# A change to a kernel

A Trainium2 kernel in raw Bass. Each change is traced through the code before it is run; then its result is given, and at the end why.

## The inputs

From the reference program:

~~~python
kernel_name = 'mk_sandwich_d2_jaxref_r8_11ab31'
~~~

The reference program's inputs, by name, type and shape:

~~~text
L0_attn_resid: float32 [1, 1024, 512]
L0_attn_Wq: float32 [512, 512]
L0_attn_Wk: float32 [512, 128]
L0_attn_Wv: float32 [512, 128]
L0_attn_Wo: float32 [512, 512]
L0_ffn_qweight_gu: uint32 [64, 2752]
L0_ffn_qzeros_gu: uint32 [4, 344]
L0_ffn_scales_gu: float32 [4, 2752]
L0_ffn_g_idx_gu: int32 [512]
L0_ffn_qweight_down: uint32 [172, 512]
L0_ffn_qzeros_down: uint32 [10, 64]
L0_ffn_scales_down: float32 [10, 512]
L0_ffn_g_idx_down: int32 [1376]
L1_attn_w_q: float32 [512, 4096]
L1_attn_w_k: float32 [512, 1024]
L1_attn_w_v: float32 [512, 1024]
L1_attn_w_o: float32 [4096, 512]
L1_ffn_W_base: float32 [512, 512]
L1_ffn_b_base: float32 [512]
L1_ffn_W_router: float32 [8, 512]
L1_ffn_lora_A: float32 [8, 16, 512]
L1_ffn_lora_B: float32 [8, 512, 16]
~~~

## The kernel

This version passes the check below. Parts that the changes do not touch are left out, as marked.

~~~python
from contextlib import ExitStack, contextmanager
import concourse.bass as bass
import concourse.mybir as mybir
F32 = mybir.dt.float32
F32R = mybir.dt.float32r
I32 = mybir.dt.int32
U32 = mybir.dt.uint32
ALU = mybir.AluOpType
ACT = mybir.ActivationFunctionType
AX = mybir.AxisListType
P = 128
T = 1024
D = 512
KT = D // P
TB = T // P
HALF = 512
# ... lines 17 to 23 left out
INTER = 1376
NIBBLES = 8
GU_GROUPS = 4
DN_GROUPS = INTER // 128
FT = -(-INTER // P)
# ... lines 29 to 32 left out
class Core:
    def __init__(self, nc, ctx):
        self.nc, self.own = nc, []
        self.banks = [ctx.enter_context(nc.psum_tensor(f"bank{i}", [P, HALF], F32)) for i in range(4)]
        self.slots = [ctx.enter_context(nc.psum_tensor(f"slot{i}", [P, 2 * HALF], F32)) for i in range(2)]
    def sem(self, name):
        handle = self.nc.alloc_semaphore(name=name)
        self.own.append(handle)
        return handle
    @contextmanager
    def stage(self, name):
        before, self.own = self.own, []
# ... lines 45 to 51 left out
    ident, mask, eps, ones = tensors
# ... lines 53 to 65 left out
def seam(core, name, consts, acc, xh, xl, x_src, x_dst, residual, last, ahead=(), on_pool=None):
    nc = core.nc
    ident, mask, eps, ones = consts
    src = x_src.rearrange("(b p) d -> p b d", p=P)
    dst = x_dst.rearrange("(b p) d -> p b d", p=P) if x_dst is not None else None
    with core.stage(name) as sb:
        x_in = sb("x_in", [P, TB, D]) if residual else acc
        xn = sb("xn", [P, TB, D])
        stats = [sb(f"stats{i}", [P, TB, 6]) for i in range(2)]
        mv = [sb(f"mv{i}", [P, TB, 2]) for i in range(2)]
        std = [sb(f"std{i}", [P, TB]) for i in range(2)]
        rstd = [sb(f"rstd{i}", [P, TB]) for i in range(2)]
        shift = sb("shift", [P, TB])
        x_loaded = [core.sem(f"{name}_x_loaded{h}") for h in range(2)]
        stored = core.sem(f"{name}_stored")
# ... lines 81 to 84 left out
        x_new = core.sem(f"{name}_x_new")
        x_new_dve = core.sem(f"{name}_x_new_dve")
        shifted = core.sem(f"{name}_shifted")
        xn_ready = core.sem(f"{name}_xn_ready")
# ... lines 89 to 93 left out
        with nc.Block() as block:
# ... lines 95 to 139 left out
                def statistics(i, h, ready):
                    blocks = range(h * hb, (h + 1) * hb)
                    for b in blocks:
                        ready(b)
                        dve.bn_stats(stats[i][:, b, :], acc[:, b, :]).then_inc(stat, 1)
                    for n, b in enumerate(blocks):
                        dve.wait_ge(stat, count[0] + n + 1)
                        dve.bn_aggr(mv[i][:, b, :], stats[i][:, b, :]).then_inc(stat, 1)
                    count[0] += 2 * hb
                def root(i, h, n):
                    dve.wait_ge(std_ready, n)
                    dve.reciprocal(rstd[i][:, h * hb:(h + 1) * hb], std[i][:, h * hb:(h + 1) * hb]).then_inc(stat, 1)
                    count[0] += 1
                    dve.wait_ge(stat, count[0])
# ... lines 154 to 185 left out
            def _(pe):
                if last:
                    return
                for n in range(2 * KT):
# ... lines 190 to 192 left out
                    for b in range(hb):
                        pe.wait_ge(xn_ready, h * hb + b + 1)
                        t = pe.transpose(core.banks[n % 4][:, b * P:(b + 1) * P], xn[:, h * hb + b, k * P:(k + 1) * P],
                                         ident[:, :])
# ... lines 197 to 208 stand in the diff
        self.std = [small(i, 2) for i in range(2)]
        self.rstd = [small(i, 3) for i in range(2)]
        self.shift = [small(i, 4) for i in range(2)]
        sem = lambda n: core.sem(f"{name}_{n}")
        self.x_loaded = [sem(f"x_loaded{i}") for i in range(self.RING)]
        self.stored = [sem(f"stored{i}") for i in range(self.RING)]
        self.summed = [sem(f"summed{i}") for i in range(2)]
        self.spread = [sem(f"spread{i}") for i in range(2)]
# ... lines 217 to 246 stand in the diff
    def scalar(self, act, s):
# ... lines 248 to 255 stand in the diff
        if 0 <= b < TB:
# ... lines 257 to 269 stand in the diff
        dve.bn_aggr(self.mv[i][:, b, :], self.stats[i][:, b, :]).then_inc(self.spread[i], 1)
# ... lines 271 to 276 stand in the diff
    def vector(self, dve, s):
        last = self.turned_to is None
        if s < TB:
# ... lines 280 to 307 stand in the diff
            pe.wait_ge(self.lo, b - 1)
        for k in range(KT):
# ... lines 310 to 313 left out
        mm = pe.matmul(out, w, m, start=start and n == 0, stop=stop and n == len(pairs) - 1)
# ... lines 315 to 317 left out
class Layer0Weights:
    NW = 2 * D + 3 * P
    SW = D + 2 * P
    def __init__(self, raw, cos, sin, io):
        self.raw, self.cos, self.sin = raw, cos, sin
# ... lines 323 to 332 left out
def project_layer0(core, consts, xh, xl, weights, q_scr, k_scr, v32, k_stack, q_first):
    nc = core.nc
    ident, mask, eps, ones = consts
    raw, cos, sin, NW, SW = weights.raw, weights.cos, weights.sin, weights.NW, weights.SW
    QK = D // P + 1
    with core.stage("p0") as sb:
        wh = sb("wh", [P, KT, NW], F32R)
        wl = sb("wl", [P, KT, NW], F32R)
# ... lines 341 to 346 left out
        w_hi = core.sem("p0_w_hi")
# ... lines 348 to 546 left out
    tiles = [it for it in pe if it[0] == "S"]
# ... lines 548 to 550 left out
    home, after, users, at = [], [], [None] * 4, 0
# ... lines 552 to 565 left out
    ident, mask, eps, ones = consts
    UNITS, RING, PT, QBUFS = 2 * KV, RING0, PT0, 3
# ... lines 568 to 581 left out
        low = [sb(f"low{i}", [P, GH, 4]) for i in range(LEAD0 + 1)]
        mm = [sb(f"mm{i}", [P, P]) for i in range(2)]
# ... lines 584 to 590 left out
        zeros_set = core.sem("a0_zeros_set")
# ... lines 592 to 753 left out
def attention(core, name, layer, consts, acc, xh, xl, io):
    nc = core.nc
    ident, mask, eps, ones = consts
# ... lines 757 to 817 left out
    with core.stage(name) as sb:
# ... lines 819 to 821 left out
        low = sb("low", [P, NB, 4])
# ... lines 823 to 827 left out
        wo_h = sb("wo_h", [P, AJ, D], F32R)
        wo_l = sb("wo_l", [P, AJ, D], F32R)
# ... lines 830 to 841 left out
            k_stack = sb("k_stack", [DQ, KV, T], F32R)
# ... lines 843 to 856 left out
        w_hi = core.sem(f"{name}_w_hi")
# ... lines 858 to 869 left out
        acc_zero = core.sem(f"{name}_acc_zero")
# ... lines 871 to 881 left out
        read = lambda g, n: g * N + (N0 + n + 1 + 2)
# ... lines 883 to 904 left out
        with nc.Block() as block:
# ... lines 906 to 911 left out
                def load(g, what, j):
                    if what == "kv":
                        sp.wait_ge(kv_split, g + (j + 1))
                        for s, w in enumerate((io["wk"], io["wv"])):
                            sp.dma_start(wkv_raw[:, :, s * P:(s + 1) * P],
                                         w.rearrange("(k p) n -> p k n", p=P)[:, :, bass.ds(g * P + j * P, P)]).then_inc(kv_loaded, 16)
                    elif what == "q":
                        sp.wait_ge(q_split, g * GH + (j + 1))
                        sp.dma_start(wq_raw[:, j % 2, :, :], io["wq"].rearrange("(k p) n -> p k n", p=P)
                                     [:, :, bass.ds(g * (GH * P) + j * P, P)]).then_inc(q_loaded[j % 2], 16)
                    else:
                        sp.wait_ge(wo_split, g * GH + (j + 1))
                        sp.dma_start(wo_raw[:, j % 2, :],
                                     io["wo"][bass.ds(g * (GH * P) + j * P, P), :]).then_inc(wo_loaded[j % 2], 16)
# ... lines 926 to 1045 left out
                def high(g, n, count, dst, scale):
                    act.wait_ge(slot_full, full(g, n))
                    act.activation(dst, slot_of(n)[:, :], ACT.Copy, scale=scale).then_inc(hi_done, 1)
# ... lines 1049 to 1200 left out
            def _(pe):
# ... lines 1202 to 1319 left out
                    item(0, place_start, it)
# ... lines 1321 to 1329 stand in the diff
    def spread_rows(src, out, rows, cols):
        sp.dma_start(out, src.unsqueeze(1).to_broadcast([rows // NIBBLES, NIBBLES, cols])).then_inc(sem, 16)
    for k in range(KT):
        for s in range(2):
# ... lines 1334 to 1340 stand in the diff
    with core.stage("s1") as sb:
        at_h, at_l = sb("at_h", [P, KT, T], F32R), sb("at_l", [P, KT, T], F32R)
        at_banks = [core.slots[n // 2][:, n % 2 * HALF:(n % 2 + 1) * HALF] for n in range(4)]
        out_bank = lambda b: core.banks[b % 2]
        hot_gu, zero_gu, hot_dn, sel_gu, sel_dn = (tables[n] for n in ("hot_gu", "zero_gu", "hot_dn", "sel_gu", "sel_dn"))
        shift, raw, nibble = tables["shift"], tables["raw"], tables["nibble"]
# ... lines 1347 to 1357 stand in the diff
        zq_loaded, scale_loaded, raw_loaded = core.sem("s1_zq_loaded"), core.sem("s1_scale_loaded"), core.sem("s1_raw_loaded")
        sel_zero, hots_zero = core.sem("s1_sel_zero"), core.sem("s1_hots_zero")
        id_step, hots_set, hots_turned, hot_copied = (core.sem(f"s1_{n}") for n in ("id_step", "hots_set", "hots_turned", "hot_copied"))
# ... lines 1361 to 1377 stand in the diff
                sp.dma_start(shift[:, :], io["shift"]).then_inc(group_loaded, 16)
# ... lines 1379 to 1381 left out
                sp.dma_start(ids[32 + FT - 1:32 + FT, 0:F_LAST],
                             io["idx_dn"][(FT - 1) * P:INTER].rearrange("(a p) -> a p", a=1)).then_inc(ids_loaded, 16)
# ... lines 1384 to 1392 stand in the diff
                pool.memset(sel_dn[:, :].bitcast(F32), 0.0).then_inc(sel_zero, 1)
                pool.memset(zero_gu[0:64, :].bitcast(F32), 0.0).then_inc(sel_zero, 1)
# ... lines 1395 to 1398 left out
                pool.wait_ge(scale_lo, 1)
# ... lines 1400 to 1407 stand in the diff
                    act.wait_ge(at_turned, n + 1)
                    k, cols = n % KT, slice(n // KT * HALF, (n // KT + 1) * HALF)
                    act.activation(at_h[:, k, cols], at_banks[n % 4], ACT.Copy).then_inc(at_hi, 1)
# ... lines 1411 to 1413 left out
                act.wait_ge(sel_zero, 3)
                act.activation(sel_dn[0:GROUPS, :], scale_dn, ACT.Copy).then_inc(scale_hi, 1)
# ... lines 1416 to 1430 stand in the diff
            def _(dve):
                def low(n):
# ... lines 1433 to 1481 stand in the diff
                    k, h = n % KT, n // KT
                    if n >= 4:
                        pe.wait_ge(at_lo, n - 3)
# ... lines 1485 to 1494 stand in the diff
                project(0)
# ... lines 1496 to 1500 left out
                for b in range(TB):
                    if b < len(HOT_BANKS):
                        if b == 0:
# ... lines 1504 to 1514 stand in the diff
    CHUNKS = 3
    with core.stage("f0") as sb:
        hot_tile = sb("hot_tile", [P, 2, P], F32R)
        hot_gu, zero_gu, hot_dn, sel_gu, sel_dn = (tables[n] for n in ("hot_gu", "zero_gu", "hot_dn", "sel_gu", "sel_dn"))
# ... lines 1519 to 1530 stand in the diff
            "selected",
            "diff_done",
# ... lines 1533 to 1542 left out
        ADDED = 8 + 8 * (FT - 1)
        ahead_loaded = core.sem("f0_ahead_loaded")
        way = Seam(core, "s2", consts, x_src, x_dst, lambda b: acc[:, b, :], lambda eng, b: eng.wait_ge(S["added"], ADDED + b + 1),
                   Seam.tiles(sb), (xh, xl), (core.banks[2], core.banks[3]))
# ... lines 1547 to 1565 left out
        with nc.Block() as block:
            @block.sync
            def _(sp):
# ... lines 1569 to 1578 left out
                way.sync(sp)
                sp.wait_ge(ahead_loaded, 16 * len(ahead))
# ... lines 1581 to 1587 stand in the diff
                    pool.sem_inc(S["own_pool"], 1)
                    pool.tensor_tensor(l, flat(weight[:, (par + c) % 2, :], c, F), h.bitcast(F32),
                                       ALU.subtract).then_inc(S["w_lo"], 1)
                def body(f, par, F, F_next):
                    for h in range(2):
# ... lines 1593 to 1596 left out
                        pool.sem_inc(S["own_pool"], 1)
                        pool.tensor_tensor(hl[0:F, cols], hid[0:F, h, :], hh[0:F, cols].bitcast(F32),
# ... lines 1599 to 1606 stand in the diff
            @block.scalar
            def _(act):
                def hot(f, par, F):
                    act.wait_ge(S["selected"], f * CHUNKS)
                    act.activation(hot_tile[:, par, 0:F], hot_dn[:, bass.ds(f * P, F)].bitcast(F32), ACT.Copy).then_inc(S["hot_copied"], 1)
                def high(f, par, c, F):
                    h, l = parts(par, c, F)
                    act.wait_ge(S["weight_done"], f * CHUNKS + (c + 1))
                    act.activation(h, flat(weight[:, (par + c) % 2, :], c, F), ACT.Copy).then_inc(S["w_hi"], 1)
                def body(f, par, F, F_next):
                    for h in range(2):
# ... lines 1618 to 1625 left out
                        act.wait_ge(S["dn"], f * 8 + (4 * h + 4))
# ... lines 1627 to 1644 stand in the diff
                        dve.tensor_scalar(nibble[:, par, :], raw[:, par, :], shift[:, 0:1], 15, ALU.logical_shift_right,
                                          ALU.bitwise_and).then_inc(S["unpacked"], 1)
# ... lines 1647 to 1652 left out
                def weights(f, par, c, F):
                    n = (par + c) % 2
                    begin = first_tile(f)
                    dve.wait_ge(S["selected"], f * CHUNKS + (c + 1 + CHUNKS))
                    dve.wait_ge(S["unpacked"], f + (2 if F == P else 3))
                    if not begin or c:
                        dve.wait_ge(S["weight_done"], f * CHUNKS + c)
                    dve.tensor_tensor(flat(diff[:, n, :], c, F), chunk(nibble, par, c, F), flat(zero_bank, c, F),
                                      ALU.subtract).then_inc(S["diff_done"], 1)
                    dve.wait_ge(S["diff_done"], f * CHUNKS + (c + 1))
                    if not begin or c == 2:
                        dve.wait_ge(S["w_lo"], f * CHUNKS + (c - 1))
                    dve.tensor_tensor(flat(weight[:, n, :], c, F), flat(diff[:, n, :], c, F), flat(scale_bank, c, F),
                                      ALU.mult).then_inc(S["weight_done"], 1)
# ... lines 1667 to 1674 left out
                def body(f, par, F, F_next):
                    if F_next:
                        unpack(f + 1, 1 - par, F_next)
                    for h in range(2):
# ... lines 1679 to 1681 left out
                        if h == 0 and not first_tile(f):
                            for b in range(4, 8):
                                add(f - 1, b)
                    if F_next:
# ... lines 1686 to 1701 stand in the diff
                        pe.wait_ge(S["weight_done"], f * CHUNKS + c)
                    if c == 2:
                        pe.wait_ge(S["hot_copied"], f + 1)
                        hot = hot_tile[:, par, 0:F]
                        pe.matmul(zero_bank[0:F, :], hot[64:64 + GD, :], sel_dn[64:64 + GD, :], start=True, stop=True)
                        mm = pe.matmul(scale_bank[0:F, :], hot[0:32 + GD, :], sel_dn[0:32 + GD, :], start=True, stop=True)
                    else:
                        pe.sem_inc(S["own_pe"], 1)
                        for i in range(2):
                            hot = hot_gu[:, (2 * c + i) * P:(2 * c + i + 1) * P]
                            cols = bass.ds(f * P, F)
                            zo, so = (b[:, i * 2 * P:(i + 1) * 2 * P].rearrange("p (s n) -> p s n", s=2)[:, :, 0:F]
                                      for b in (zero_bank, scale_bank))
                            pe.matmul(zo, zero_gu[0:64 + GD, (2 * c + i) * P:(2 * c + i + 1) * P], sel_gu[0:64 + GD, :, cols], start=True, stop=True)
                            mm = pe.matmul(so, hot[0:32 + GD, :], sel_gu[0:32 + GD, :, cols], start=True, stop=True)
                    mm.then_inc(S["selected"], 1)
# ... lines 1718 to 1726 left out
                def body(f, par, F, F_next):
# ... lines 1728 to 1741 left out
                            down(f - 1, 1 - par, 1, P)
# ... lines 1743 to 1750 stand in the diff
                    way.tensor(pe, b)
# ... lines 1752 to 1757 left out
         "before": sb("m_before", [P, EXPERTS, EXPERTS])}
# ... lines 1759 to 1765 left out
def lora_mixture(core, consts, acc, xh, xl, inputs):
    nc = core.nc
    ident, mask, eps, ones = consts
    ER = EXPERTS * RANK
    with core.stage("m") as sb:
        wb, la, wr, lb, bias, before = (inputs[n] for n in ("wb", "la", "wr", "lb", "bias", "before"))
        NW = D + ER + EXPERTS
# ... lines 1773 to 1835 left out
                def step(ins):
                    steps[0] += 1
                    ins.then_inc(r, 1)
                    dve.wait_ge(r, steps[0])
# ... lines 1840 to 1925 left out
def program(nc, io, out):
    with ExitStack() as ctx, ExitStack() as ctx_w:
        core = Core(nc, ctx)
        sb = lambda n, shape, dt=F32: ctx.enter_context(nc.sbuf_tensor(n, shape, dt))
        ident, mask, eps, ones = sb("ident", [P, P]), sb("mask", [P, T]), sb("eps", [P, 1]), sb("ones", [P, P])
        consts = (ident, mask, eps, ones)
        acc = sb("acc", [P, TB, D])
# ... lines 1933 to 1938 stand in the diff
                nc.sbuf_tensor("q_first", [P, 2, GH, HALF], F32R) as q_first:
            with nc.sbuf_tensor("xh0", [P, KT, T], F32R) as xh, nc.sbuf_tensor("xl0", [P, KT, T], F32R) as xl:
                with nc.sbuf_tensor("w0", [P, KT, Layer0Weights.NW], F32) as raw, nc.sbuf_tensor("cos", [P, T], F32) as cos, \
                        nc.sbuf_tensor("sin", [P, T], F32) as sin:
                    weights = Layer0Weights(raw, cos, sin, io)
# ... lines 1944 to 1959 stand in the diff
            ahead = [(wkv_raw[:, :, i * P:(i + 1) * P], io[f"L1_attn_w_{w}"].rearrange("(k p) n -> p k n", p=P)[:, :, 0:P])
# ... lines 1961 to 1999 left out
def kernel(**inputs):
# ... lines 2001 to 2006 left out
    fed = {f"in_{name}": a for name, a in arrays.items()}
    io = {name: nc.dram_tensor(f"in_{name}", a.shape, mybir.dt.from_np(a.dtype), kind="ExternalInput").ap()
# ... lines 2009 to 2013 left out
~~~

## The check

Each version is built for the chip and then run in the instruction-level simulator with its race detector on. The run must end, and the outputs must be finite and agree with the reference within bounds. A version can fail by a data race, a semaphore race, a deadlock, NaN or inf, wrong values, a read of memory that it has not written, or a refusal by the build. The simulator fills memory that was never written with NaN and refuses most reads of bytes that still belong to an earlier tile.

## Change 1, to the kernel above

~~~diff
--- before.py
+++ after.py
@@ -197,12 +197,13 @@
                     t.then_inc(turned, 1)
 class Seam:
     RING = 4
+    STEPS = TB + 3
     def __init__(self, core, name, consts, x_src, x_dst, out, ready, tiles, turned_to=None, turn_banks=None):
         self.ident, _, self.eps, _ = consts
         self.src = x_src.rearrange("(b p) d -> b p d", p=P)
         self.dst = x_dst.rearrange("(b p) d -> b p d", p=P)
         self.out, self.ready, self.turn_banks, self.turned_to = out, ready, turn_banks, turned_to
-        self.x_in, self.x_new, self.xn, self.small = tiles
+        self.x, self.y, self.xn, self.small = tiles
         small = lambda n, i: self.small[:, n * TB * 6 + i * TB:n * TB * 6 + (i + 1) * TB]
         self.stats = [self.small[:, 2 * TB * 6 + i * TB * 6:2 * TB * 6 + (i + 1) * TB * 6].rearrange("p (b s) -> p b s", s=6) for i in range(2)]
         self.mv = [self.small[:, i * TB * 6:i * TB * 6 + 2 * TB].rearrange("p (b s) -> p b s", s=2) for i in range(2)]
@@ -217,30 +218,32 @@
         self.rooted = [sem(f"rooted{i}") for i in range(2)]
         self.inverted = [sem(f"inverted{i}") for i in range(2)]
         self.shifted = [sem(f"shifted{i}") for i in range(2)]
-        self.normed, self.x_ready, self.xn_ready = sem("normed"), sem("x_ready"), sem("xn_ready")
+        self.y_ready, self.x_ready, self.xn_ready = sem("y_ready"), sem("x_ready"), sem("xn_ready")
         self.turned, self.hi, self.lo = sem("turned"), sem("hi"), sem("lo")
     SMALL = 4 * TB * 6
     @staticmethod
     def tiles(sb):
-        return (sb("x_in", [P, Seam.RING, D])[:, :, :], sb("x_new", [P, Seam.RING, D])[:, :, :],
+        return (sb("x", [P, Seam.RING, D])[:, :, :], sb("y", [P, Seam.RING, D])[:, :, :],
                 sb("xn", [P, 2, D])[:, :, :], sb("small", [P, Seam.SMALL])[:, :])
     def load(self, sp, b):
+        r = b % self.RING
         if b >= self.RING:
-            sp.wait_ge(self.x_ready, b - self.RING + 1)
-        sp.dma_start(self.x_in[:, b % self.RING, :], self.src[b]).then_inc(self.x_loaded[b % self.RING], 16)
+            sp.wait_ge(self.stored[r], 16 * (b // self.RING))
+        sp.dma_start(self.x[:, r, :], self.src[b]).then_inc(self.x_loaded[r], 16)
     def sync(self, sp):
         for b in range(TB):
-            if b + self.RING < TB:
-                self.load(sp, b + self.RING)
             sp.wait_ge(self.x_ready, b + 1)
-            sp.dma_start(self.dst[b], self.x_new[:, b % self.RING, :]).then_inc(self.stored[b % self.RING], 16)
+            sp.dma_start(self.dst[b], self.x[:, b % self.RING, :]).then_inc(self.stored[b % self.RING], 16)
+            if b and b - 1 + self.RING < TB:
+                self.load(sp, b - 1 + self.RING)
         for i in range(self.RING):
             sp.wait_ge(self.stored[i], 16 * (TB // self.RING))
     def gpsimd(self, pool, b):
         r = b % self.RING
-        pool.wait_ge(self.x_loaded[r], 16 * (b // self.RING + 1))
-        pool.wait_ge(self.normed, b + 1)
-        pool.tensor_tensor(self.x_new[:, r, :], self.x_new[:, r, :], self.x_in[:, r, :], ALU.add).then_inc(self.x_ready, 1)
+        pool.wait_ge(self.y_ready, b + 1)
+        pool.wait_ge(self.shifted[0], b + 1)
+        pool.tensor_tensor(self.x[:, r, :], self.y[:, r, :], self.shift[0][:, b:b + 1].to_broadcast([P, D]),
+                           ALU.add).then_inc(self.x_ready, 1)
     def root(self, act, i, b):
         act.wait_ge(self.spread[i], b + 1)
         act.activation(self.std[i][:, b:b + 1], self.mv[i][:, b, 1:2], ACT.Sqrt, bias=self.eps[:, 0:1]).then_inc(self.rooted[i], 1)
@@ -248,8 +251,6 @@
         last = self.turned_to is None
         if s < TB:
             self.root(act, 0, s)
-        if not last and 0 <= s - 1 < TB:
-            self.root(act, 1, s - 1)
         if last:
             return
         b = s - 1
@@ -257,13 +258,15 @@
             act.wait_ge(self.shifted[1], b + 1)
             if b >= 2:
                 act.wait_ge(self.turned, b - 1)
-            act.activation(self.xn[:, b % 2, :], self.x_new[:, b % self.RING, :], ACT.Identity, scale=self.rstd[1][:, b:b + 1],
+            act.activation(self.xn[:, b % 2, :], self.y[:, b % self.RING, :], ACT.Identity, scale=self.rstd[1][:, b:b + 1],
                            bias=self.shift[1][:, b:b + 1]).then_inc(self.xn_ready, 1)
         b = s - 2
         if 0 <= b < TB:
             act.wait_ge(self.turned, b + 1)
             act.activation(self.turned_to[0][:, :, b * P:(b + 1) * P], self.turn_banks[b % 2][:, :].rearrange("p (k t) -> p k t", k=KT),
                            ACT.Copy).then_inc(self.hi, 1)
+        if s < TB:
+            self.root(act, 1, s)
     def statistics(self, dve, i, b, x):
         dve.bn_stats(self.stats[i][:, b, :], x).then_inc(self.summed[i], 1)
         dve.wait_ge(self.summed[i], b + 1)
@@ -271,6 +274,7 @@
     def inverse(self, dve, i, b):
         dve.wait_ge(self.rooted[i], b + 1)
         dve.reciprocal(self.rstd[i][:, b:b + 1], self.std[i][:, b:b + 1]).then_inc(self.inverted[i], 1)
+    def shift_of(self, dve, i, b):
         dve.wait_ge(self.inverted[i], b + 1)
         dve.scalar_tensor_tensor(self.shift[i][:, b:b + 1], self.mv[i][:, b, 0:1], -1.0, self.rstd[i][:, b:b + 1],
                                  ALU.mult, ALU.mult).then_inc(self.shifted[i], 1)
@@ -280,28 +284,29 @@
             self.ready(dve, s)
             self.statistics(dve, 0, s, self.out(s))
         if not last and 0 <= s - 1 < TB:
-            dve.wait_ge(self.x_ready, s)
-            self.statistics(dve, 1, s - 1, self.x_new[:, (s - 1) % self.RING, :])
-        if s < TB:
-            dve.wait_ge(self.rooted[0], s + 1)
-            dve.reciprocal(self.rstd[0][:, s:s + 1], self.std[0][:, s:s + 1]).then_inc(self.inverted[0], 1)
-            dve.wait_ge(self.inverted[0], s + 1)
-            if s >= self.RING:
-                dve.wait_ge(self.stored[s % self.RING], 16 * (s // self.RING))
-                if not last:
-                    dve.wait_ge(self.xn_ready, s - self.RING + 1)
-            dve.tensor_scalar(self.x_new[:, s % self.RING, :], self.out(s), self.mv[0][:, s, 0:1], self.rstd[0][:, s:s + 1],
-                              ALU.subtract, ALU.mult).then_inc(self.normed, 1)
-        if last:
-            return
-        if 0 <= s - 1 < TB:
             self.inverse(dve, 1, s - 1)
-        b = s - 2
-        if 0 <= b < TB:
+            self.shift_of(dve, 1, s - 1)
+        b = s - 3
+        if not last and 0 <= b < TB:
             dve.wait_ge(self.hi, b + 1)
             cols = slice(b * P, (b + 1) * P)
             dve.tensor_tensor(self.turned_to[1][:, :, cols], self.turn_banks[b % 2][:, :].rearrange("p (k t) -> p k t", k=KT),
                               self.turned_to[0][:, :, cols].bitcast(F32), ALU.subtract).then_inc(self.lo, 1)
+        if s < TB:
+            r = s % self.RING
+            self.inverse(dve, 0, s)
+            dve.wait_ge(self.x_loaded[r], 16 * (s // self.RING + 1))
+            if s >= self.RING:
+                dve.wait_ge(self.x_ready, s - self.RING + 1)
+                if not last:
+                    dve.wait_ge(self.xn_ready, s - self.RING + 1)
+            dve.wait_ge(self.inverted[0], s + 1)
+            dve.scalar_tensor_tensor(self.y[:, r, :], self.out(s), self.rstd[0][:, s:s + 1], self.x[:, r, :],
+                                     ALU.mult, ALU.add).then_inc(self.y_ready, 1)
+            self.shift_of(dve, 0, s)
+            if not last:
+                dve.wait_ge(self.y_ready, s + 1)
+                self.statistics(dve, 1, s, self.y[:, r, :])
     def tensor(self, pe, b):
         pe.wait_ge(self.xn_ready, b + 1)
         if b >= 2:
@@ -1321,9 +1326,13 @@
                 for u in range(2):
                     unit(0, place_start, True, u)
                 turns(pe, turn)
+ZERO_GU = GU_GROUPS * NIBBLES
+ZERO_ROWS = ZERO_GU + DN_GROUPS * NIBBLES
 def swiglu_tables(sb):
     return {"hot_gu": sb("f0_hot_gu", [P, D], F32R), "zero_gu": sb("f0_zero_gu", [P, D], F32R), "hot_dn": sb("f0_hot_dn", [P, FT * P], F32R),
             "sel_gu": sb("f0_sel_gu", [P, 2, INTER], F32R), "sel_dn": sb("f0_sel_dn", [P, D], F32R),
+            "wh": sb("f0_wh", [P, 2, KT, 2, P], F32R), "wl": sb("f0_wl", [P, 2, KT, 2, P], F32R),
+            "dh": sb("f0_dh", [P, 2, D], F32R), "dl": sb("f0_dl", [P, 2, D], F32R),
             "shift": sb("f0_shift", [P, 1], U32),
             "raw": sb("f0_raw", [P, 2, 3 * HALF], U32), "nibble": sb("f0_nibble", [P, 2, 3 * HALF], U32)}
 def load_nibbles(sp, io, raw, par, f, F, sem):
@@ -1334,7 +1343,7 @@
             spread_rows(io["qgu"][k * 16:(k + 1) * 16, bass.ds(f * P + s * INTER, F)],
                         raw[:, par, (2 * k + s) * P:(2 * k + s) * P + F], P, F)
     spread_rows(io["qdn"][bass.ds(f * (P // NIBBLES), F // NIBBLES), :], raw[0:F, par, 2 * HALF:3 * HALF], F, D)
-def finish_layer0(core, consts, xh, xl, ctxn, wo_h, wo_l, x_src, x_dst, tables, io):
+def finish_layer0(core, consts, xh, xl, ctxn, wo_h, wo_l, x_src, x_dst, tables, io, zeros_scr):
     nc = core.nc
     ident, mask, eps, ones = consts
     GROUPS, TILES = DN_GROUPS, KT + FT
@@ -1347,11 +1356,18 @@
         ids, idf, wrap = sb("ids", [HALF // 8, P], I32), sb("idf", [HALF // 8, P]), sb("wrap", [HALF // 8, P])
         id_of = sb("id_of", [P, TILES])
         group = sb("group", [P, GROUPS])
-        hots = sb("hots", [P, TILES, P])
+        HOT = 80
+        hots = nibble[:, 1, 0:TILES * HOT].bitcast(F32).rearrange("p (t r) -> p t r", r=HOT)
+        spare = raw[:, 1, :].bitcast(F32)
+        x_tile, y_tile = sb("x", [P, Seam.RING, D]), sb("y", [P, Seam.RING, D])
         pack = sb("pack", [P, 2 * INTER + D])
+        diff, weight = pack[:, 0:HALF], pack[:, HALF:3 * HALF].rearrange("p (i n) -> p i n", i=2)
         scale_gu, scale_dn = pack[0:GU_GROUPS, 0:2 * INTER], pack[0:GROUPS, 2 * INTER:2 * INTER + D]
-        bits_gu, bits_dn = pack[64:64 + GU_GROUPS, 0:2 * INTER].bitcast(U32), pack[96:96 + GROUPS, 0:D].bitcast(U32)
-        zq_gu, zq_dn = sb("zq_gu", [P, 2 * INTER // NIBBLES], U32), sb("zq_dn", [P, D // NIBBLES], U32)
+        words, dn_words, per_row = INTER * 2 // NIBBLES // NIBBLES, D // NIBBLES // NIBBLES, INTER // 4
+        zq, bits, zeros = sb("zq", [ZERO_ROWS, words], U32), sb("bits", [ZERO_ROWS, per_row], U32), sb("zeros", [ZERO_ROWS, per_row], F32R)
+        wh, wl, dh, dl = (tables[n] for n in ("wh", "wl", "dh", "dl"))
+        chunk_parts = [(wh[:, 0, 2 * c:2 * c + 2, :, :], wl[:, 0, 2 * c:2 * c + 2, :, :]) for c in range(2)] + [(dh[:, 0, :], dl[:, 0, :])]
+        like = lambda t, c: t if c == 2 else t.rearrange("p (k s n) -> p k s n", k=2, s=2)
         at_turned, at_hi, at_lo = core.sem("s1_at_turned"), core.sem("s1_at_hi"), core.sem("s1_at_lo")
         out_done = core.sem("s1_out_done")
         ids_set, ids_loaded, group_loaded = core.sem("s1_ids_set"), core.sem("s1_ids_loaded"), core.sem("s1_group_loaded")
@@ -1361,17 +1377,21 @@
         ids_turned, id_of_set = core.sem("s1_ids_turned"), core.sem("s1_id_of_set")
         bits_set, zeros_set, scale_hi, scale_lo = (core.sem(f"s1_{n}") for n in ("bits_set", "zeros_set", "scale_hi", "scale_lo"))
         unpacked = core.sem("s1_unpacked")
+        zq_set, zeros_out, zeros_back, acc_zero = (core.sem(f"s1_{n}") for n in ("zq_set", "zeros_out", "zeros_back", "acc_zero"))
+        selected, diff_done, weight_done, w_hi, w_lo = (core.sem(f"s1_{n}") for n in ("selected", "diff_done", "weight_done", "w_hi", "w_lo"))
         way = Seam(core, "s1", consts, x_src, x_dst, lambda b: out_bank(b)[:, :], lambda eng, b: eng.wait_ge(out_done, b + 1),
-                   Seam.tiles(sb), (xh, xl), (core.banks[2], core.banks[3]))
+                   (x_tile[:, :, :], y_tile[:, :, :], spare[:, 0:2 * D].rearrange("p (i d) -> p i d", i=2),
+                    spare[:, 2 * D:2 * D + Seam.SMALL]), (xh, xl), (core.banks[2], core.banks[3]))
         HOT_BANKS = [(t, min(t + 4, TILES)) for t in range(0, TILES, 4)]
-        hot_out = [hot_gu[:, :]] + [hot_dn[:, (t0 - KT) * P:(t1 - KT) * P] for t0, t1 in HOT_BANKS[1:]]
+        hot_out = [hot_gu[0:HOT, :]] + [hot_dn[0:HOT, (t0 - KT) * P:(t1 - KT) * P] for t0, t1 in HOT_BANKS[1:]]
         with nc.Block() as block:
             @block.sync
             def _(sp):
                 for b in range(2):
                     way.load(sp, b)
-                sp.dma_start(zq_gu[64:64 + GU_GROUPS, :], io["qzeros_gu"]).then_inc(zq_loaded, 16)
-                sp.dma_start(zq_dn[96:96 + GROUPS, :], io["qzeros_dn"]).then_inc(zq_loaded, 16)
+                sp.wait_ge(zq_set, 1)
+                sp.dma_start(zq[0:ZERO_GU, :], io["qzeros_gu"].rearrange("g (i c) -> (g i) c", i=NIBBLES)).then_inc(zq_loaded, 16)
+                sp.dma_start(zq[ZERO_GU:ZERO_ROWS, 0:dn_words], io["qzeros_dn"].rearrange("g (i c) -> (g i) c", i=NIBBLES)).then_inc(zq_loaded, 16)
                 sp.dma_start(scale_gu, io["scales_gu"]).then_inc(scale_loaded, 16)
                 sp.dma_start(scale_dn, io["scales_dn"]).then_inc(scale_loaded, 16)
                 sp.dma_start(group[:, :], io["group"]).then_inc(group_loaded, 16)
@@ -1384,9 +1404,18 @@
                 for b in range(2, way.RING):
                     way.load(sp, b)
                 load_nibbles(sp, io, raw, 0, 0, P, raw_loaded)
+                sp.wait_ge(zeros_set, 1)
+                sp.dma_start(zeros_scr, zeros[:, :].bitcast(F32)).then_inc(zeros_out, 16)
+                sp.wait_ge(zeros_out, 16)
+                sp.wait_ge(sel_zero, 3)
+                sp.dma_start(sel_gu[64:64 + GU_GROUPS, :, :].bitcast(F32).rearrange("g s n -> g (s n)"),
+                             zeros_scr[0:ZERO_GU, :].rearrange("(g i) c -> g (i c)", i=NIBBLES)).then_inc(zeros_back, 16)
+                sp.dma_start(sel_dn[64:64 + GROUPS, :].bitcast(F32).rearrange("g (i c) -> g i c", i=NIBBLES),
+                             zeros_scr[ZERO_GU:ZERO_ROWS, 0:D // NIBBLES].rearrange("(g i) c -> g i c", i=NIBBLES)).then_inc(zeros_back, 16)
                 way.sync(sp)
             @block.gpsimd
             def _(pool):
+                pool.memset(zq[:, :], 0).then_inc(zq_set, 1)
                 pool.memset(ids[:, :], 0).then_inc(ids_set, 1)
                 pool.memset(hots[:, :, :], 0.0).then_inc(hots_zero, 1)
                 pool.memset(sel_gu[:, :, :].bitcast(F32), 0.0).then_inc(sel_zero, 1)
@@ -1400,8 +1429,20 @@
                 pool.tensor_tensor(sel_gu[32:32 + GU_GROUPS, :, :].rearrange("g s n -> g (s n)"), scale_gu,
                                    sel_gu[0:GU_GROUPS, :, :].bitcast(F32).rearrange("g s n -> g (s n)"), ALU.subtract).then_inc(scale_lo, 1)
                 pool.wait_ge(scale_lo, 2)
-                for b in range(TB):
+                def low_weight(c):
+                    pool.wait_ge(w_hi, c + 1)
+                    pool.tensor_tensor(chunk_parts[c][1], like(weight[:, c % 2, :], c), chunk_parts[c][0].bitcast(F32),
+                                       ALU.subtract).then_inc(w_lo, 1)
+                for b in range(4):
                     way.gpsimd(pool, b)
+                pool.wait_ge(at_turned, 2 * KT)
+                pool.memset(ctxn[:, :, :], 0.0).then_inc(acc_zero, 1)
+                for b in range(4, TB):
+                    way.gpsimd(pool, b)
+                    if b > 4:
+                        low_weight(b - 5)
+                pool.wait_ge(acc_zero, 1)
+                pool.wait_ge(w_lo, 3)
             @block.scalar
             def _(act):
                 def high(n):
@@ -1416,15 +1457,19 @@
                 for n in range(KT, 2 * KT):
                     high(n)
                 act.activation(sel_gu[0:GU_GROUPS, :, :].rearrange("g s n -> g (s n)"), scale_gu, ACT.Copy).then_inc(scale_hi, 1)
-                for s in range(TB + 2):
+                for s in range(Seam.STEPS):
                     way.scalar(act, s)
-                    if 2 <= s < 2 + len(HOT_BANKS):
-                        i = s - 2
+                    if 1 <= s < 1 + len(HOT_BANKS):
+                        i = s - 1
                         act.wait_ge(hots_turned, i + 1)
                         t0, t1 = HOT_BANKS[i]
-                        act.activation(hot_out[i], at_banks[i][:, 0:(t1 - t0) * P], ACT.Copy).then_inc(hot_copied, 1)
+                        act.activation(hot_out[i], at_banks[i][0:HOT, 0:(t1 - t0) * P], ACT.Copy).then_inc(hot_copied, 1)
                         if i == 0:
-                            act.activation(zero_gu[64:P, :], at_banks[0][64:P, :], ACT.Copy).then_inc(hot_copied, 1)
+                            act.activation(zero_gu[64:HOT, :], at_banks[0][64:HOT, :], ACT.Copy).then_inc(hot_copied, 1)
+                    if s in (6, 7, 8):
+                        c = s - 6
+                        act.wait_ge(weight_done, c + 1)
+                        act.activation(chunk_parts[c][0], like(weight[:, c % 2, :], c), ACT.Copy).then_inc(w_hi, 1)
                 act.wait_ge(hot_copied, len(HOT_BANKS) + 1)
                 act.wait_ge(scale_hi, 2)
             @block.vector
@@ -1433,49 +1478,66 @@
                     dve.wait_ge(at_hi, n + 1)
                     k, cols = n % KT, slice(n // KT * HALF, (n // KT + 1) * HALF)
                     dve.tensor_tensor(at_l[:, k, cols], at_banks[n % 4], at_h[:, k, cols].bitcast(F32), ALU.subtract).then_inc(at_lo, 1)
-                def zero_bits(zq, bits, s0, s1):
-                    v = bits.rearrange("g (c s) -> g c s", s=NIBBLES)
-                    for s in range(s0, s1):
-                        dve.tensor_scalar(v[:, :, s], zq, 4 * s, 15, ALU.logical_shift_right, ALU.bitwise_and).then_inc(bits_set, 1)
+                def unpack_zeros():
+                    dve.wait_ge(zq_loaded, 32)
+                    v = bits[:, :].rearrange("g (c s) -> g c s", s=NIBBLES)
+                    for s in range(NIBBLES):
+                        dve.tensor_scalar(v[:, :, s], zq[:, :], 4 * s, 15, ALU.logical_shift_right, ALU.bitwise_and).then_inc(bits_set, 1)
+                    dve.wait_ge(bits_set, NIBBLES)
+                    dve.tensor_scalar(zeros[:, :], bits[:, :], 1.0, None, ALU.add).then_inc(zeros_set, 1)
                 for n in range(KT):
                     low(n)
-                dve.wait_ge(zq_loaded, 32)
-                zero_bits(zq_gu[64:64 + GU_GROUPS, :], bits_gu, 0, NIBBLES)
+                unpack_zeros()
                 for n in range(KT, 2 * KT):
                     low(n)
-                zero_bits(zq_dn[96:96 + GROUPS, :], bits_dn, 0, NIBBLES)
-                dve.wait_ge(bits_set, 2 * NIBBLES)
-                dve.wait_ge(sel_zero, 3)
-                dve.tensor_scalar(sel_gu[64:64 + GU_GROUPS, :, :].rearrange("g s n -> g (s n)"), bits_gu, 1.0, None, ALU.add).then_inc(zeros_set, 1)
-                dve.tensor_scalar(sel_dn[64:64 + GROUPS, :], bits_dn, 1.0, None, ALU.add).then_inc(zeros_set, 1)
                 steps = [0]
                 def step(make):
                     for rows, g in ((slice(0, 32), GU_GROUPS), (slice(32, 64), GROUPS)):
                         make(rows, float(g)).then_inc(id_step, 1)
                     steps[0] += 2
                     dve.wait_ge(id_step, steps[0])
-                dve.wait_ge(ids_loaded, 48)
-                dve.wait_ge(group_loaded, 32)
-                step(lambda c, g: dve.tensor_copy(idf[c, :], ids[c, :]))
-                step(lambda c, g: dve.tensor_scalar(wrap[c, :], idf[c, :], 0.0, g, ALU.is_lt, ALU.mult))
-                step(lambda c, g: dve.tensor_tensor(idf[c, :], idf[c, :], wrap[c, :], ALU.add))
-                step(lambda c, g: dve.tensor_scalar(wrap[c, :], idf[c, :], 0.0, g - 1, ALU.max, ALU.min))
-                dve.wait_ge(hots_zero, 1)
-                dve.wait_ge(ids_turned, 1)
-                dve.tensor_copy(id_of[:, 0:KT], at_banks[0][:, 0:KT]).then_inc(id_of_set, 1)
-                dve.tensor_copy(id_of[:, KT:TILES], at_banks[0][:, 32:32 + FT]).then_inc(id_of_set, 1)
-                dve.wait_ge(id_of_set, 2)
-                for r in (0, 32, 64):
-                    dve.tensor_tensor(hots[:, :, r:r + GROUPS], id_of[:, :].unsqueeze(2).to_broadcast([P, TILES, GROUPS]),
-                                      group[:, :].unsqueeze(1).to_broadcast([P, TILES, GROUPS]), ALU.is_equal).then_inc(hots_set, 1)
-                for s in range(TB + 2):
+                def group_ids():
+                    dve.wait_ge(ids_loaded, 48)
+                    step(lambda c, g: dve.tensor_copy(idf[c, :], ids[c, :]))
+                    step(lambda c, g: dve.tensor_scalar(wrap[c, :], idf[c, :], 0.0, g, ALU.is_lt, ALU.mult))
+                    step(lambda c, g: dve.tensor_tensor(idf[c, :], idf[c, :], wrap[c, :], ALU.add))
+                    step(lambda c, g: dve.tensor_scalar(wrap[c, :], idf[c, :], 0.0, g - 1, ALU.max, ALU.min))
+                def one_hots():
+                    dve.wait_ge(group_loaded, 32)
+                    dve.wait_ge(hots_zero, 1)
+                    dve.wait_ge(ids_turned, 1)
+                    dve.tensor_copy(id_of[:, 0:KT], at_banks[0][:, 0:KT]).then_inc(id_of_set, 1)
+                    dve.tensor_copy(id_of[:, KT:TILES], at_banks[0][:, 32:32 + FT]).then_inc(id_of_set, 1)
+                    dve.wait_ge(id_of_set, 2)
+                    for r in (0, 32, 64):
+                        dve.tensor_tensor(hots[:, :, r:r + GROUPS], id_of[:, :].unsqueeze(2).to_broadcast([P, TILES, GROUPS]),
+                                          group[:, :].unsqueeze(1).to_broadcast([P, TILES, GROUPS]), ALU.is_equal).then_inc(hots_set, 1)
+                def first_weights(c):
+                    dve.wait_ge(selected, c + 1)
+                    if c == 0:
+                        dve.wait_ge(scale_lo, 2)
+                        dve.wait_ge(unpacked, 1)
+                    else:
+                        dve.wait_ge(weight_done, c)
+                    if c == 2:
+                        dve.wait_ge(w_lo, 1)
+                    dve.tensor_tensor(like(diff, c), like(nibble[:, 0, c * HALF:(c + 1) * HALF], c), like(at_banks[2 * (c % 2)], c),
+                                      ALU.subtract).then_inc(diff_done, 1)
+                    dve.wait_ge(diff_done, c + 1)
+                    dve.tensor_tensor(like(weight[:, c % 2, :], c), like(diff, c), like(at_banks[2 * (c % 2) + 1], c),
+                                      ALU.mult).then_inc(weight_done, 1)
+                group_ids()
+                for s in range(Seam.STEPS):
                     way.vector(dve, s)
-                    if s == TB - 1:
+                    if s == 0:
+                        one_hots()
+                    if s == 3:
                         dve.wait_ge(raw_loaded, 9 * 16)
                         dve.tensor_scalar(nibble[:, 0, :], raw[:, 0, :], shift[:, 0:1], 15, ALU.logical_shift_right,
                                           ALU.bitwise_and).then_inc(unpacked, 1)
-                dve.wait_ge(zeros_set, 2)
-                dve.wait_ge(unpacked, 1)
+                    if s in (5, 6, 7):
+                        first_weights(s - 5)
+                dve.wait_ge(weight_done, 3)
             @block.tensor
             def _(pe):
                 for n in range(2 * KT):
@@ -1485,10 +1547,26 @@
                     for b in range(4):
                         t = pe.transpose(at_banks[n % 4][:, b * P:(b + 1) * P], ctxn[:, 4 * h + b, k * P:(k + 1) * P], ident[:, :])
                     t.then_inc(at_turned, 1)
+                def select_first(c):
+                    zero, scale = at_banks[2 * (c % 2)], at_banks[2 * (c % 2) + 1]
+                    pe.wait_ge(hot_copied, len(HOT_BANKS) + 1)
+                    pe.wait_ge(zeros_back, 32)
+                    pe.wait_ge(scale_lo, 2)
+                    if c == 2:
+                        pe.wait_ge(weight_done, 1)
+                        pe.matmul(zero, hot_dn[64:64 + GROUPS, 0:P], sel_dn[64:64 + GROUPS, :], start=True, stop=True)
+                        mm = pe.matmul(scale, hot_dn[0:32 + GROUPS, 0:P], sel_dn[0:32 + GROUPS, :], start=True, stop=True)
+                    else:
+                        for i in range(2):
+                            k = 2 * c + i
+                            zo, so = (t[:, i * 2 * P:(i + 1) * 2 * P].rearrange("p (s n) -> p s n", s=2) for t in (zero, scale))
+                            pe.matmul(zo, zero_gu[0:64 + GROUPS, k * P:(k + 1) * P], sel_gu[0:64 + GROUPS, :, 0:P], start=True, stop=True)
+                            mm = pe.matmul(so, hot_gu[0:32 + GROUPS, k * P:(k + 1) * P], sel_gu[0:32 + GROUPS, :, 0:P], start=True, stop=True)
+                    mm.then_inc(selected, 1)
                 def project(b):
                     pe.wait_ge(at_lo, 4 * (b // 4 + 1))
                     if b >= 2:
-                        pe.wait_ge(way.normed, b - 1)
+                        pe.wait_ge(way.y_ready, b - 1)
                     toks = slice(b * P, (b + 1) * P)
                     products(pe, out_bank(b)[:, :], [pr for k in range(KT) for pr in three(
                         at_h[:, k, toks], at_l[:, k, toks], wo_h[:, k, :], wo_l[:, k, :])]).then_inc(out_done, 1)
@@ -1504,11 +1582,13 @@
                             pe.wait_ge(hots_set, 3)
                         t0, t1 = HOT_BANKS[b]
                         for t in range(t0, t1):
-                            mm = pe.transpose(at_banks[b][:, (t - t0) * P:(t - t0 + 1) * P], hots[:, t, :], ident[:, :])
+                            mm = pe.transpose(at_banks[b][0:HOT, (t - t0) * P:(t - t0 + 1) * P], hots[:, t, :], ident[:, :])
                         mm.then_inc(hots_turned, 1)
                     way.tensor(pe, b)
                     if b + 3 < TB:
                         project(b + 3)
+                    if b in (3, 4, 5):
+                        select_first(b - 3)
 def swiglu(core, consts, acc, xh, xl, tables, io, x_src, x_dst, ahead):
     nc = core.nc
     G, GD, WIDE = GU_GROUPS, DN_GROUPS, 2 * INTER
@@ -1519,12 +1599,10 @@
         shift, raw, nibble = tables["shift"], tables["raw"], tables["nibble"]
         diff = sb("diff", [P, 2, HALF])
         weight = sb("weight", [P, 2, HALF])
-        wh, wl = sb("wh", [P, 2, KT, 2, P], F32R), sb("wl", [P, 2, KT, 2, P], F32R)
-        dh, dl = sb("dh", [P, 2, D], F32R), sb("dl", [P, 2, D], F32R)
+        wh, wl, dh, dl = (tables[n] for n in ("wh", "wl", "dh", "dl"))
         gate, hid = sb("gate", [P, 2, HALF]), sb("hid", [P, 2, HALF])
         hh, hl = sb("hh", [P, T], F32R), sb("hl", [P, T], F32R)
         S = {n: core.sem(f"f0_{n}") for n in (
-            "acc_zero",
             "raw_loaded0", "raw_loaded1",
             "unpacked",
             "hot_copied",
@@ -1581,7 +1659,7 @@
             @block.gpsimd
             def _(pool):
                 pool.sem_inc(S["h_lo"], 2)
-                pool.memset(acc[:, :, :], 0.0).then_inc(S["acc_zero"], 1)
+                pool.sem_inc(S["w_lo"], CHUNKS)
                 def low(f, par, c, F):
                     h, l = parts(par, c, F)
                     pool.wait_ge(S["w_hi"], f * CHUNKS + (c + 1))
@@ -1599,8 +1677,6 @@
                                            ALU.subtract).then_inc(S["h_lo"], 1)
                     if F_next:
                         low(f + 1, 1 - par, 2, F_next)
-                for c in range(CHUNKS):
-                    low(0, 0, c, P)
                 turns(pool, body)
                 for b in range(TB):
                     way.gpsimd(pool, b)
@@ -1627,18 +1703,18 @@
                         act.activation(hh[0:F, cols], hid[0:F, h, :], ACT.Copy).then_inc(S["h_hi"], 1)
                     if F_next:
                         high(f + 1, 1 - par, 2, F_next)
-                act.activation(hot_tile[:, 0, :], hot_dn[:, 0:P].bitcast(F32), ACT.Copy).then_inc(S["hot_copied"], 1)
-                for c in range(CHUNKS):
-                    high(0, 0, c, P)
+                act.sem_inc(S["hot_copied"], 1)
+                act.sem_inc(S["w_hi"], CHUNKS)
                 turns(act, body)
-                for s in range(TB + 2):
+                for s in range(Seam.STEPS):
                     way.scalar(act, s)
             @block.vector
             def _(dve):
                 dve.sem_inc(S["unpacked"], 2)
                 dve.sem_inc(S["hid"], 2)
                 dve.sem_inc(S["added"], 8)
-                dve.wait_ge(S["acc_zero"], 1)
+                dve.sem_inc(S["diff_done"], CHUNKS)
+                dve.sem_inc(S["weight_done"], CHUNKS)
                 def unpack(f, par, F):
                     dve.wait_ge(S[f"raw_loaded{par}"], (f + 2 - par) * (LOADS // 2))
                     if F == P:
@@ -1686,16 +1762,14 @@
                         weights(f + 1, 1 - par, 2, F_next)
                     for b in range(4):
                         add(f, b)
-                for c in range(CHUNKS):
-                    weights(0, 0, c, P)
                 turns(dve, body)
-                for s in range(TB + 2):
+                for s in range(Seam.STEPS):
                     if TB // 2 <= s < TB:
                         add(FT - 1, s)
                     way.vector(dve, s)
             @block.tensor
             def _(pe):
-                pe.sem_inc(S["selected"], CHUNKS)
+                pe.sem_inc(S["selected"], 2 * CHUNKS)
                 pe.sem_inc(S["dn"], 8)
                 def select(f, par, c, F):
                     if c or not first_tile(f):
@@ -1743,8 +1817,6 @@
                     if F_next:
                         select(f + 1, 1 - par, 2, F_next)
                     down(f, par, 0, F)
-                for c in range(CHUNKS):
-                    select(0, 0, c, P)
                 turns(pe, body)
                 down(FT - 1, 0, 1, F_LAST)
                 for b in range(TB):
@@ -1933,6 +2005,7 @@
         x_scr = [nc.dram_tensor(f"x_after_{i}", (T, D), F32).ap() for i in range(3)]
         q_scr = nc.dram_tensor("q_parts", (2, D, T), F32).ap()
         k_scr = nc.dram_tensor("k_parts", (2, P, T), F32).ap()
+        zeros_scr = nc.dram_tensor("zeros", (ZERO_ROWS, INTER // 4), F32).ap()
         constants(core, consts, io["ident"], io["mask"])
         resid = io["L0_attn_resid"].rearrange("b t d -> (b t) d")
         with nc.sbuf_tensor("v32", [P, TB, KV, 2 * DH0], F32) as v32, nc.sbuf_tensor("k_stack", [P, KV, T], F32R) as k_stack, \
@@ -1944,16 +2017,15 @@
                     seam(core, "s0", consts, acc, xh, xl, resid, None, False, False, weights.loads, weights.swap)
                     project_layer0(core, consts, xh, xl, weights, q_scr, k_scr, v32, k_stack, q_first)
             right = ctx_w.enter_context
-            ctxn = right(nc.sbuf_tensor("ctxn", [P, TB, D], F32, side="right"))
             wo_h, wo_l = (right(nc.sbuf_tensor(n, [P, KT, D], F32R, side="right")) for n in ("wo_h", "wo_l"))
-            attention0(core, consts, v32, k_stack, q_first, q_scr, io["L0_attn_Wo"], wo_h, wo_l, ctxn)
+            attention0(core, consts, v32, k_stack, q_first, q_scr, io["L0_attn_Wo"], wo_h, wo_l, acc)
         xh, xl = sb("xh", [P, KT, T], F32R), sb("xl", [P, KT, T], F32R)
         with ExitStack() as ctx_f:
             tables = swiglu_tables(lambda n, shape, dt=F32: ctx_f.enter_context(nc.sbuf_tensor(n, shape, dt)))
             fed = {"qgu": io["L0_ffn_qweight_gu"], "qdn": io["L0_ffn_qweight_down"], "qzeros_gu": io["L0_ffn_qzeros_gu"],
                    "qzeros_dn": io["L0_ffn_qzeros_down"], "scales_gu": io["L0_ffn_scales_gu"], "scales_dn": io["L0_ffn_scales_down"],
                    "idx_gu": io["L0_ffn_g_idx_gu"], "idx_dn": io["L0_ffn_g_idx_down"], "group": io["group"], "shift": io["shift"]}
-            finish_layer0(core, consts, xh, xl, ctxn, wo_h, wo_l, resid, x_scr[0], tables, fed)
+            finish_layer0(core, consts, xh, xl, acc, wo_h, wo_l, resid, x_scr[0], tables, fed, zeros_scr)
             ctx_w.close()
             wq_raw = right(nc.sbuf_tensor("wq_raw", [P, 2, KT, P], F32, side="right"))
             wkv_raw = right(nc.sbuf_tensor("wkv_raw", [P, KT, 2 * P], F32, side="right"))
~~~

### Trace

**Step 1. The diff in order.**
- `Seam`: `STEPS = TB + 3`. Rings `x`, `y`; semaphore `y_ready` replaces `normed`. `load` waits on `stored`, the store reads `x`, and Pool computes `x = y + shift`.
- `scalar`/`vector`: root 1 moves to the end of the step, `shift_of` is split out, `lo` moves to `s-3`, and second statistics are taken from `y`.
- `swiglu_tables`: adds `wh, wl, dh, dl`.
- `finish_layer0`: `zeros_scr` added. `hots` lives in `nibble[:,1]` with width 80, seam scratch in `raw[:,1]`, `diff`/`weight` in `pack`. Zeros go through DRAM. `hot_out` narrows to 80 rows. First weights are built here, and `ctxn` (now `acc`) is zeroed here.
- `swiglu`: the first-tile select, weights, high and low are dropped and semaphores are preset.
- `program`: `acc` replaces `ctxn`, and `zeros` is a DRAM tensor.

**Step 2. Seam arithmetic and small tile.** y = out·rstd + x, shift = -mean·rstd, x_new = y + shift. Row statistics of y differ only in mean, so `xn` from y with its own mean is the same. `small(i, 4)` passes n=i, giving offsets 32..40 and 80..88. `stats` uses 96..192 and SMALL is 192. The ranges are disjoint.

**Step 3. Seam ring.** Block 0 uses slot 0. `load(4)` is issued at sync b=1 after `stored[0] >= 16`; `load(7)` at b=4 after `stored[3] >= 16`. At s=4, y slot 0 is rewritten after `x_ready >= 1` (Pool read) and `xn_ready >= 1` (ScalarE read). The DVE reader finished at its `summed` wait. At s=7 both thresholds are 4. Pool writes x[r] after `y_ready`, so DVE's read of x has ended; `shifted[0]` covers the scalar.

**Step 4. Does the new step order deadlock?** DVE step s waits `rooted[1] >= s`, given at the end of act step s-1, which needs only DVE step s-1. `lo` of s-3 waits for `hi`, given in act step s-1, which needs `turned` s-2 from PE after `xn_ready` s-2, act step s-2. PE `tensor(s-3)` needs `lo` s-4, from DVE step s-1. The last `lo`, b=7, runs at s=10, inside STEPS=11. No cycle.

**Step 5. Output banks.** `project(b)` waits `y_ready >= b-1`, so block b-2's last reader of `banks[b%2]` is complete. `project(2)` needs DVE step 0 only, and `one_hots` follows that step. The PE lines for the ids transpose are left out.

**Step 6. First weights.** At PE b=3, `select_first(0)` waits `hot_copied >= 5`. Act step 4 gives the last copy, after `hots_turned >= 4` from the start of PE b=3. DVE after s=5 waits `selected >= 1`: given at b=3. Act after s=6 needs `weight_done >= 1`. Pool after gpsimd(5) needs `w_hi >= 1`. DVE after s=7 needs `selected >= 3` (PE b=5, needing `xn_ready >= 6` from act step 6) and `w_lo >= 1`. All advance. For c=2, banks 0 and 1 are rewritten after `weight_done >= 1`, whose instructions read both. `weight[:,0]` is rewritten after `w_lo >= 1`, which implies `w_hi >= 1`. Overwriting `pack` waits `scale_lo >= 2`, which follows both scale reads.

**Step 7. Zeros.** gu: 344 words split 8×43, expanding to 344 values; 8 rows make 2752. dn: 64 words split 8×8, giving 64 values. Rows are 32+80=112. `pool.memset(zq)` covers the dn rows' unused columns. DRAM is read back after `zeros_out >= 16`, and `sel_zero >= 3` precedes the write into `sel_gu`/`sel_dn`; PE waits `zeros_back >= 32`.

**Step 8. Space.** In bytes per partition during s1: constants 5124, acc 16384, xh/xl 32768, wo 16384, tables about 71936, at_h/at_l 32768, ids group 1536, id_of and group 100, x/y 16384, pack 13056, zq/bits/zeros 2924. The total is 209364 against about 212,800 usable (the Trainium skill's SBUF page gives about 208 KiB after the descriptor scratch). It is tight by about 3,500 bytes but fits, as far as printed allocations show. `hots` takes 15·80=1200 of 1536 words; seam scratch 1216 of 1536.

**Step 9. Zeroing acc.** Pool waits `at_turned >= 8`, so all transposes from `ctxn` have completed. `acc` is next added to in the following block.

**Step 10. swiglu presets.** `selected` starts at 6; f=1, c=0 waits 7. `weight_done` starts at 3; `select` for f=1 waits 3. `w_lo`, `w_hi`, `diff_done` are 3 and `hot_copied` is 1; f=1 waits 2. The counts agree. `down(0)` reads `dh/dl` slot 0, written by `chunk_parts[2]`.

**Step 11. Who writes all rows now read?** Rows 0..79 of `hot_gu` are written; matmuls read up to row 41. `zero_gu` has 0..63 from the memset and 64..79 from ScalarE; matmuls read to 73. `hot_dn` is now written through `hot_dn[0:HOT, ...]` and `at_banks[i][0:HOT, ...]`, HOT=80. Does any reader take more rows? In `swiglu`, the unchanged `hot` does: `act.activation(hot_tile[:, par, 0:F], hot_dn[:, bass.ds(f * P, F)].bitcast(F32), ACT.Copy)`. That reads all 128 partitions, so rows 80..127 of `hot_dn` are read.

**Step 12. Does anything else fill those rows?** The old `hot_out` wrote `hot_dn[:, ...]` in full. The `sel_zero` count of 3 is used up by `sel_gu`, `sel_dn` and `zero_gu[0:64]`; no printed line clears `hot_dn`. The unseen Pool lines stand where the scale low part of `sel_dn` must be formed. The removed f=0 copy in `swiglu` was also full width, but the copy in `hot` remains and its wait `S["selected"], f * CHUNKS` shows it runs for later tiles. Would values suffer? PE reads only `hot[64:74]` and `hot[0:42]` of `hot_tile`, so extra rows reach no output. The fault is the read itself, of bytes this tensor never received.

**Step 13. Weighing.** Ordering, counts, banks and capacity hold. The read of `hot_dn` rows 80..127 is certain on every schedule, at the first `hot` call in `swiglu`. The bytes are either NaN or left from an attention-stage tensor, and the check names such a read as a failure. NaN being reported instead is the lesser alternative. The forecast is a read of unwritten memory.

Verdict before the run: it reads memory that it has not written, or goes out of bounds (chance of passing: 13 in 100).

### Result

The version read memory that it had not written, or went out of bounds.

~~~text
RuntimeError: Attempt to read data for sbuf tensor f0_hot_dn (id: 65) accessed memory that's potentially conflicting with
  - k_stack (line 2011, 
~~~

## Trying a fix

Step 11 found it: `hot` in `swiglu` reads 128 partitions of `f0_hot_dn`, whose rows 80 to 127 stay unwritten. The message's id 65 belongs to that tensor; line 2011 belongs to `k_stack`, the earlier holder of the bytes. The message is cut after it.

~~~diff
--- before.py
+++ after.py
@@ -1685,5 +1685,5 @@
                 def hot(f, par, F):
                     act.wait_ge(S["selected"], f * CHUNKS)
-                    act.activation(hot_tile[:, par, 0:F], hot_dn[:, bass.ds(f * P, F)].bitcast(F32), ACT.Copy).then_inc(S["hot_copied"], 1)
+                    act.activation(hot_tile[0:64 + GD, par, 0:F], hot_dn[0:64 + GD, bass.ds(f * P, F)].bitcast(F32), ACT.Copy).then_inc(S["hot_copied"], 1)
                 def high(f, par, c, F):
                     h, l = parts(par, c, F)
~~~

The copy now covers rows 0 to 73, all inside the 80 rows that `hot_out` fills, and the two matmuls of `select` take only rows 0 to 41 and 64 to 73 of `hot_tile`. No count and no allocation changes. The remaining risk is a second fault hidden behind the first, most likely in a left-out wait on `own_pe` or `own_pool`, whose tile 0 increments the change removed. A pass is more likely than not. Chance of passing: 75 in 100.

The patched version passed the check.

The run confirms that the read of `f0_hot_dn` past its written rows was the only fault that the check met. The patched version was not run on a chip. The patch cures the fault: the copy stays inside the written rows, and no overlap or part of the change is given up. The risk named for left-out waits on `own_pe` or `own_pool`, a guess, did not show. No other printed place needs mending.

## Why change 1 failed

The deciding rule is the check's own: most reads of bytes that still belong to an earlier tile are refused, as this activation's was. Before the change, the full-width copy into `hot_dn[:, ...]` gave all 128 partitions data, so the full read in `hot` was safe.

A chip would likely be unharmed (not run). The copy works partition by partition, and the matmuls use `hot[64:64 + GD, :]` and `hot[0:32 + GD, :]`, with `GD` = 10, so stale rows 80..127 of `hot_tile` reach no product.

The trace in hindsight. The forecast of the trace was right. Step 11 decided it by setting the `HOT` = 80 written rows against the 128-partition read in `hot`.

Step 4 has two false statements. "which needs only DVE step s-1": act step s-1 also waits for `turned` on block s-3 before `self.root(act, 1, s)`, so it needs PE too. "needs `lo` s-4, from DVE step s-1": count s-4 is block s-5, whose `lo` comes in DVE step s-2. Its finding of no cycle still stands with these values.

The result settles the alternative in step 13: the read was refused because the bytes were left from an earlier tile, and NaN was not what the check reported. Step 5 left the ids transpose open, and step 8 rests partly on printed allocations only; the patched version keeps both unchanged and passes.

To carry over. When a change narrows the partitions written to a shared table, list every reader of that table, including unchanged helpers in later stages, and compare each reader's partition range with the new written range.
